# A change to a kernel

A Trainium2 kernel in raw Bass. Each change is traced through the code before it is run; then its result is given, and at the end why.

## The inputs

From the reference program:

~~~python
kernel_name = 'mk_xattn_ffn_d2_seqx_r8_e7f5ba'
~~~

The reference program's inputs, by name, type and shape:

~~~text
x: float32 [16, 128, 256]
ctx_2048: float32 [16, 128, 256]
mask_Bx1x2048_fk1: float32 [16, 1, 256]
L0_xattn_ssm_kernel: float32 [16, 256]
L0_xattn_D: float32 [16]
L0_ffn_gate_w: float32 [1024, 256]
L0_ffn_gate_b: float32 [1024]
L0_ffn_val_w: float32 [1024, 256]
L0_ffn_val_b: float32 [1024]
L0_ffn_out_w: float32 [256, 1024]
L0_ffn_out_b: float32 [256]
L1_xattn_Wq: float32 [128, 128]
L1_xattn_bq: float32 [128]
L1_xattn_Wk: float32 [128, 128]
L1_xattn_bk: float32 [128]
L1_xattn_Wv: float32 [128, 128]
L1_xattn_bv: float32 [128]
L1_ffn_Wc: float32 [512, 256]
L1_ffn_temperature: float32 []
L1_ffn_genes: float32 [512, 32]
L1_ffn_Wd: float32 [256, 32]
L1_ffn_Wu: float32 [256, 32]
L1_ffn_norm_w: float32 [256]
L1_ffn_scale: float32 []
~~~

## The kernel

This version passes the check below. Parts that the changes do not touch are left out, as marked.

~~~python
from contextlib import ExitStack
import concourse.bass as bass
from concourse import mybir
F32 = mybir.dt.float32
BF16 = mybir.dt.bfloat16
U32 = mybir.dt.uint32
ALU = mybir.AluOpType
ACT = mybir.ActivationFunctionType
AX = mybir.AxisListType
P = 128
MAGIC = 12582912.0
LN_EPS = 1e-5
# ... lines 13 to 26 left out
def build(nc, a, out):
    B, C, L = a["x"].shape
    H, HD = a["ssm"].shape[0], C // a["ssm"].shape[0]
    HID = a["gate_w"].shape[0]
    G, GD = a["genes"].shape
    KL, KH, KG = L // P, HID // P, G // P
# ... lines 33 to 43 left out
    assert C == P and L == 2 * P and HD == 8 and K_ALL <= HALF and KG * GD == P
# ... lines 45 to 50 left out
    with ExitStack() as ctx:
# ... lines 52 to 55 left out
        pairs = [ctx.enter_context(nc.psum_tensor(f"pair{i}", [P, 1024], F32)) for i in range(2)]
        banks = [pair[:, 512 * i:512 * (i + 1)] for pair in pairs for i in range(2)]
        banks += [ctx.enter_context(nc.psum_tensor(f"bank{i}", [P, 512], F32)) for i in range(4, 8)]
        ident = sb("ident", [P, P])
        ident16 = sb("ident16", [P, P], BF16)
        half_neg = sb("half_neg", [P, 16])
        wgvT = sb("wgvT", [P, KL, 2 * HID], BF16)
        woT = sb("woT", [P, KH, L], BF16)
        wqkvT = sb("wqkvT", [P, 3, P])
        wcT = sb("wcT", [P, KL, G])
        wduT = sb("wduT", [P, 2 * L])
        genes = sb("genes", [P, KG, GD])
# ... lines 68 to 72 left out
        ones16 = sb("ones16", [P, P], BF16)
# ... lines 74 to 84 left out
        wdu_raw = sb("wdu_raw", [P, 2, 2, KG, GD])
# ... lines 86 to 127 left out
        def ring(n, tile, shape, dt=F32):
            return [inside(tile, shape, dt) for _ in range(n)]
# ... lines 130 to 138 left out
        den32 = [sb(f"den32_{k}", [P, 32]) for k in range(2)]
        x1 = ring(2, "ctx_all", [P, L])
        x1b = ring(2, "ctx_all", [P, L])
        xq = ring(2, "ctx_all", [P, L])
        xqT = inside("ctx_all", [P, KL, P], BF16)
        s6T = inside("ctx_all", [P, P], BF16)
        xn2 = inside("ctx_all", [P, L])
        hqT = inside("ctx_all", [P, KH, P], BF16)
        x2 = inside("ctx_all", [P, 6, L])
        selectors = inside("ctx_all", [P, 2, 4 * HD])
        tanh_g = inside("w_raw", [P, 512])
        val = ring(2, "w_raw", [P, 512])
        hid = inside("w_raw", [P, HID])
        QS = ring(3, "w_raw", [P, GRP, L], BF16)
        ctx_b += ring(NC - 2, "w_raw", [P, L])
        qk = inside("w_int0", [P, 2, L])
        qk_rest = inside("w_int0", [P, 2, L])
        qk_parts = [inside(f"w_int{k + 1}", [P, 3, 2, L], BF16) for k in range(2)]
        neg_max = inside("w_int1", [P, KL, H])
        nm_rest = inside("w_int1", [P, KL, H])
        nm_parts = inside("w_int1", [P, KL, 2, 3, GRP], BF16)
        nm_rows = inside("w_int2", [P, L], BF16)[0:6 * GRP, :]
        exprT = inside("w_int2", [P, P])
        probs = ring(4, "cT", [P, 2, L * KL])
        o_quad = [inside("qT", [P, 4, L]), kv_pair[:].rearrange("p k r j i -> p (k r j i)").rearrange("p (q l) -> p q l", l=L)]
        o_nat = ring(2, "qT", [P, L])
        o_den = ring(2, "qT", [P, L])
        x3 = ring(3, "qT", [P, L])
        xr = ring(3, "qT", [P, L])
        xrT = inside("qT", [P, KL, P])
        down = inside("qT", [P, L])
        logits = ring(2, "toep", [P, G])
        left = inside("toep", [P, G])
        e_all = inside("toep", [P, G])
        e_left = inside("toep", [P, G])
        w_top = inside("toep", [P, G])
        wT = inside("toep", [P, KG, P])
        dx = inside("toep", [P, L])
        dxu = inside("toep", [P, L])
        res = [sb(f"res{k}", [P, L]) for k in range(2)]
        best = sb("best", [P, TOPK])
        best_e = sb("best_e", [P, TOPK])
        made = {}
        def s(name):
            if name not in made:
                made[name] = ctx.enter_context(nc.semaphore(name))
            return made[name]
        (MEAN1, VAR1, RSTD1, NM1, MEAN2, VAR2, RSTD2, NM2, MEAN3, VAR3, RSTD3, NM3, QX, SX, SG, KAPPA, QH, RH, SH, SO,
         NB, WS, RS, R0) = range(24)
        def col(b, n, m=1):
            return st[:, b % 2, n:n + m]
        bank16 = [b[:].bitcast(BF16) for b in banks]
        M, SC, O, X5, X6, X7 = pairs[0], pairs[1], banks[4], banks[5], banks[6], banks[7]
        tops = [slice(HALF * j, HALF * j + K_MAX) for j in range(2)]
        stacks = [slice(HALF * j, HALF * j + K_ALL) for j in range(2)]
        turn5, turn6, turn7, turn_o = {}, {}, {}, {}
        LAST = B - 1
# ... lines 196 to 201 stand in the diff
        @block.tensor
        def _(pe):
            pe.wait_ge(s("ident_ready"), 1)
            pe.sem_inc(s("ident_ready"), -1)
            def sequence(n):
                kind, at = SEQUENCES[n]
                if kind == "x":
                    pe.wait_ge(s("xn_ready"), at + 1)
                    batches = [x_all[:, 2 * at + b, :] for b in range(2)]
                else:
                    pe.wait_ge(s("mirrored"), at + 1)
                    batches = [res[b][:] for b in range(2)]
                if n >= 2:
                    pe.wait_ge(s(f"seq_T{n % 2}_taken"), n // 2)
                for b in range(2):
                    for sh in range(KL):
                        to = (KL * b + sh) * P
                        mm = pe.transpose(banks[6 + n % 2][:, to:to + P], batches[b][:, sh * P:(sh + 1) * P], ident[:])
                mm.then_inc(s(f"seq_T{n % 2}_ready"), 1)
            def convolve(u):
                q, h = u // H, u % H
                pe.wait_ge(s("kv_ready"), u + 1)
                if u >= 2:
                    pe.wait_ge(s("conv_free"), u - 1)
                rhs = kv[u % 2].rearrange("p (s b) j i -> p s (b j i)", b=QB)
                bank, n = banks[2 + u % 2], QB * HD * HD
                for lh in range(KL):
                    for sh in range(lh + 1):
                        mm = pe.matmul(bank[:, lh * n:(lh + 1) * n], toep[:, h, (lh - sh) * P:(lh - sh + 1) * P],
                                       rhs[:, sh, :], start=(sh == 0), stop=(sh == lh))
                mm.then_inc(s("conv_ready"), 1)
            def later_convolve(m, j):
                u = H + PER * m + j
                if m >= 0 and u < UNITS:
                    convolve(u)
            def weights_T(n):
                pe.wait_ge(s("w_int_ready"), n + 1)
                for half in range(2):
                    if n:
                        pe.wait_ge(s("w_T_taken"), 2 * n + half - 1)
                    for m in range(8):
                        if n < 2:
                            at = (4 * half + m % 4) * L + (m // 4) * P
                        else:
                            at = (m % 2) * HID + (4 * half + m // 2) * P
                        mm = pe.transpose(bank16[half][:, m * P:(m + 1) * P], w_int[n][:, at:at + P], ident16[:])
                    mm.then_inc(s("w_T_ready"), 1)
            def in_weights(m, n):
                if m == 0:
                    weights_T(n)
            def out_weights(m):
                if m == 0:
                    weights_T(2)
            def projection_weights(m):
                if m != 0:
                    return
                pe.wait_ge(s("small_ready"), 1)
                pe.wait_ge(s("w_T_taken"), 6)
                for n in range(3):
                    pe.transpose(banks[0][:, n * P:(n + 1) * P], small_raw[:, n, :], ident[:])
                pe.wait_ge(s("mask_rows_in"), 16)
                for k in range(KL):
                    pe.transpose(banks[0][:, 3 * P + k * B:3 * P + (k + 1) * B], mask_rows[:, k * P:(k + 1) * P], ident[0:B, 0:B])
                for n in range(2):
                    for k in range(2):
                        mm = pe.transpose(banks[1][:, (2 * n + k) * P:(2 * n + k + 1) * P],
                                          wdu_raw[:, n, k].rearrange("p r g -> p (r g)"), ident[:])
                mm.then_inc(s("w_T_ready"), 1)
            def choice_weights(m):
                if m != 0:
                    return
                pe.wait_ge(s("w_T_taken"), 7)
                for dk in range(KL):
                    for k in range(KG):
                        mm = pe.transpose(banks[dk][:, k * P:(k + 1) * P], wc_raw[:, k, dk * P:(dk + 1) * P], ident[:])
                mm.then_inc(s("w_T_ready"), 1)
            for n in range(4):
                sequence(n)
            for u in range(H):
                if u in TOEP_AT:
                    pe.wait_ge(s(f"toep{TOEP_AT.index(u)}_in"), 16)
                convolve(u)
                if u == GAMMA_AT:
                    pe.wait_ge(s("ones_ready"), 1)
                    pe.wait_ge(s("abs_sum_ready"), 1)
                    pe.matmul(X5[:, 0:3], ones[:], abs_sum[:], start=True, stop=True).then_inc(s("gamma_sum_ready"), 1)
                if 2 <= u < 2 + len(SEQUENCES) - 4:
                    sequence(u + 2)
            def take5(*user):
                if turn5:
                    pe.wait_ge(s("x5_free"), len(turn5))
# ... lines 293 to 298 stand in the diff
                else:
                    pe.wait_ge(s("seq_T0_taken"), B // 2)
                turn6[user] = len(turn6) + 1
            def take7(*user):
                if turn7:
                    pe.wait_ge(s("x7_free"), len(turn7))
                else:
                    pe.wait_ge(s("seq_T1_taken"), B // 2)
                turn7[user] = len(turn7) + 1
            def take_o(*user):
                if turn_o:
                    pe.wait_ge(s("o_free"), len(turn_o))
                turn_o[user] = len(turn_o) + 1
            def transpose_y(b):
                if not live(b):
                    return
                pe.wait_ge(s("terms_summed"), H * (b // QB + 1))
                take7("y", b)
                for sh in range(KL):
                    mm = pe.transpose(X7[:, sh * P:(sh + 1) * P], yT[:, b // QB, sh, b % QB, :], ident[:])
                mm.then_inc(s("y_T_ready"), 1)
            def transpose_xq(b):
                if not live(b):
                    return
                pe.wait_ge(s("xq_ready"), b + 1)
                pe.wait_ge(s("s6_ready"), b + 1)
                take5("xq", b)
                for n in range(KL):
                    pe.transpose(X5[:, n * P:(n + 1) * P], xq[b % 2][:, n * P:(n + 1) * P], ident[:])
                pe.transpose(bank16[5][:, 2 * L:2 * L + P], s6[b % 2][:], ident16[:]).then_inc(s("xqT_filled"), 1)
            def ffn_in(bank, at):
                for k in range(KL):
                    pe.matmul(bank[:], xqT[:, k, :], wgvT[:, k, at:at + 512], start=(k == 0), stop=False)
                return pe.matmul(bank[:], s6T, b6[:, at:at + 512], start=False, stop=True)
            def gate(b, half):
                if not live(b):
                    return
                if b == 0 and half == 0:
                    pe.wait_ge(s("b6_loaded"), 16 * (2 * NT + 3))
                    pe.wait_ge(s("w_T_taken"), 4)
                take5("gate", b, half)
                ffn_in(X5, 512 * half).then_inc(s("gate_ready"), 1)
            def value(b, half):
                if not live(b):
                    return
                take6("value", b, half)
                ffn_in(X6, HID + 512 * half).then_inc(s("value_ready"), 1)
            def transpose_hidden(b):
                if not live(b):
                    return
                take5("hid", b)
                take6("hid", b)
                for half, bank in enumerate((X5, X6)):
                    pe.wait_ge(s("hq_ready"), 2 * b + half + 1)
                    for m in range(4):
                        n = 4 * half + m
                        mm = pe.transpose(bank[:, m * P:(m + 1) * P], hid[:, n * P:(n + 1) * P], ident[:])
                    mm.then_inc(s("hidT_filled"), 1)
            def ffn_product(b):
# ... lines 358 to 361 left out
                take5("ffn", b)
                for k in range(KH):
                    if k == KH // 2:
                        pe.wait_ge(s("x6_free"), turn6["hid", b])
                    mm = pe.matmul(X5[:, 0:L], hqT[:, k, :], woT[:, k, :], start=(k == 0), stop=(k == KH - 1))
# ... lines 367 to 377 left out
            def project_v(b):
# ... lines 379 to 384 left out
                take7("v", b)
                pe.matmul(X7[:, 0:KL * C], ones16[:], bv3[:].unsqueeze(1).broadcast_to([P, KL, C]), start=True, stop=False)
                for sh in range(KL):
                    cols = slice(sh * P, (sh + 1) * P)
                    mm = pe.matmul(X7[:, cols], ctx_b[b % NC][:, cols], wqkvT[:, 2, :], start=False, stop=(sh == KL - 1))
                mm.then_inc(s("v_bank_ready"), 1)
            def maxima(b, g):
                if not live(b):
                    return
                if b == 0 and g == 0:
                    pe.wait_ge(s("w_T_taken"), 8)
                if g == 0:
                    pe.wait_ge(s(f"qs{b % 3}_loaded"), 16 * 8 * (b // 3 + 1))
                if b or g:
                    pe.wait_ge(s("max_free"), GRP * b + g)
                for th in range(KL):
                    for j in range(2):
                        rows, at = tops[j], 2 * L * j + th * L
                        mm = pe.matmul(M[:, at:at + L], QS[b % 3][rows, g, th * P:(th + 1) * P], KS[b % 3][rows, g, :],
                                       start=True, stop=True)
                mm.then_inc(s("max_ready"), 1)
            def scores(b, g):
                if not live(b):
                    return
                if b == 0 and g == 0:
                    pe.wait_ge(s("conv_free"), UNITS)
                if g == 0:
                    pe.wait_ge(s(f"max_rows{b % 2}_loaded"), 32 * (b // 2 + 1))
                if b == LAST:
                    pe.wait_ge(s("max_free"), GRP * B)
                if b or g:
                    pe.wait_ge(s("scores_free"), GRP * b + (max(g - 1, 0) if b == LAST else g))
                for sh in range(KL):
                    for j in range(2):
                        rows, at = stacks[j], 2 * L * j + sh * L
                        mm = pe.matmul(score_bank(b, g)[:, at:at + L], KS[b % 3][rows, g, sh * P:(sh + 1) * P], QS[b % 3][rows, g, :],
                                       start=True, stop=True)
                mm.then_inc(s("scores_ready"), 1)
            def values(b, q):
                if not live(b):
                    return
                if q == 0:
                    pe.wait_ge(s("x7_free"), turn7["v", b])
                pe.wait_ge(s("scores_free"), GRP * b + 2 * q + 2)
                take_o("values", b, q)
                for sh in range(KL):
                    for jj in range(4):
                        mm = pe.matmul(O[32 * jj:32 * jj + 32, 0:L], v_aug[b % 2][:, sh, 4 * q + jj, :],
                                       probs[(2 * q + jj // 2) % 4][:, jj % 2, sh * L:(sh + 1) * L], start=(sh == 0), stop=(sh == 1))
                mm.then_inc(s("o_ready"), 1)
            def gather_attention(b, q):
                if b != LAST:
                    return
                if q == 0:
                    take6("attention", b)
                    pe.wait_ge(s("selectors_ready"), 2)
                pe.wait_ge(s("o_free"), turn_o["values", b, q])
                to = slice(32 * q, 32 * q + 32)
                pe.matmul(X6[to, L:2 * L], selectors[:, 1], o_quad[b % 2][:, q, :],
                          start=True, stop=True)
                pe.matmul(X6[to, 0:L], selectors[:, 0], o_quad[b % 2][:, q, :], start=True, stop=True
                          ).then_inc(s("attention_gathered"), 1)
# ... lines 447 to 456 stand in the diff
                pe.wait_ge(s("nm_parts_ready"), b + 1)
                take_o("maxima", b)
                for th in range(KL):
                    at = th * P
                    mm = pe.transpose(bank16[4][0:6 * GRP, at:at + P],
                                      nm_parts[:, th].rearrange("p j n g -> p (j n g)"), ident16[:])
                mm.then_inc(s("nm_T_ready"), 1)
            def transpose_xr(b):
# ... lines 465 to 503 stand in the diff
            for m in range(18):
                maxima(m - 7, 0)
                transpose_maxima(m - 8)
                gate(m - 2, 0)
                logits_product(m - 10)
                maxima(m - 7, 1)
                value(m - 2, 0)
                later_convolve(m - 2, 0)
                transpose_y(m)
                later_convolve(m - 2, 1)
                in_weights(m, 0)
                in_weights(m, 1)
                gate(m - 2, 1)
                scores(m - 8, 0)
                later_convolve(m - 2, 2)
                out_weights(m - 1)
                value(m - 2, 1)
                maxima(m - 7, 2)
                transpose_weights(m - 11)
                scores(m - 8, 1)
                later_convolve(m - 2, 3)
                project_qk(m - 5)
                projection_weights(m - 1)
                maxima(m - 7, 3)
                scores(m - 8, 2)
                transpose_xq(m - 1)
                later_convolve(m - 2, 4)
                values(m - 8, 0)
                scores(m - 8, 3)
                maxima(m - 7, 4)
                expressed(m - 11)
                scores(m - 8, 4)
                values(m - 8, 1)
                later_convolve(m - 2, 5)
                maxima(m - 7, 5)
                scores(m - 8, 5)
                down_up(m - 11)
                ffn_product(m - 3)
                scores(m - 8, 6)
                maxima(m - 7, 6)
                choice_weights(m - 2)
                later_convolve(m - 2, 6)
                values(m - 8, 2)
                scores(m - 8, 7)
                maxima(m - 7, 7)
                later_convolve(m - 2, 7)
                transpose_hidden(m - 2)
                transpose_xr(m - 9)
                values(m - 8, 3)
                project_v(m - 6)
            for m in range(18, B + 11):
                gate(m - 2, 0)
                maxima(m - 7, 0)
                transpose_maxima(m - 8)
                logits_product(m - 10)
                maxima(m - 7, 1)
# ... lines 560 to 574 left out
                expressed(m - 11)
# ... lines 576 to 580 left out
                down_up(m - 11)
# ... lines 582 to 597 left out
        def _(sp):
# ... lines 599 to 646 left out
            sp.dma_start(genes[:], a["genes"].rearrange("(k p) c -> p k c", p=P)).then_inc(s("genes_in"), 16)
# ... lines 648 to 677 left out
            def load_x(b):
                if not live(b):
                    return
                if b >= 2:
                    sp.wait_ge(s("x7_free"), turn7["y", b - 2])
# ... lines 683 to 739 left out
            def write_attention(b):
                if not live(b) or b == LAST:
# ... lines 742 to 749 left out
            def load_attention(b):
                if not live(b) or b == LAST:
# ... lines 752 to 761 left out
            def write_inverses(b):
                if not live(b) or b == LAST:
# ... lines 764 to 767 left out
            def spread_inverses(b):
                if not live(b) or b == LAST:
# ... lines 770 to 806 left out
        def _(pool):
            pool.memset(ident[:], 0.0)
# ... lines 809 to 812 left out
            for m in (ident, ident16):
# ... lines 814 to 838 left out
            def clear_operands():
# ... lines 840 to 843 left out
                pool.memset(ones16[:], 1.0)
# ... lines 845 to 930 left out
            def add_output_bias(b):
                if not live(b):
                    return
                pool.wait_ge(s("x7_free"), turn7["y", b])
                if b >= 2:
                    pool.wait_ge(s("x5_free"), turn5["ffn", b - 2])
# ... lines 937 to 961 left out
            def gate_times_value(b, half):
# ... lines 963 to 965 left out
                pool.wait_ge(s("x5_free"), turn5["gate", b, half])
# ... lines 967 to 998 left out
            def make_selectors(b):
                if b != LAST:
                    return
                by_head = ident[:].rearrange("p (j e) -> p j e", e=32)
# ... lines 1003 to 1005 left out
            def add_attention(b):
                if not live(b) or b == LAST:
# ... lines 1008 to 1013 left out
            def normalise_x3(b):
# ... lines 1015 to 1017 left out
                normalise(b, x3[b % 3], xr[b % 3], MEAN3, RSTD3, 1.0 + RMS_EPS, RMS_EPS * LN_EPS, 3, "xr_ready")
            def chosen_weights(b):
                if not live(b) or b == LAST:
# ... lines 1021 to 1024 left out
                pool.tensor_tensor(w_top, e_all, e_left, ALU.subtract).then_inc(s("w_ready"), 1)
            def down_times_xr(b):
                if not live(b) or b == LAST:
                    return
                pool.wait_ge(s("down_ready"), b + 1)
                if b >= 1:
                    pool.wait_ge(s("x7_free"), turn7["down_up", b - 1])
                pool.tensor_tensor(dx, down, xr[b % 3], ALU.mult).then_inc(s("dx_ready"), 1)
            def final_sum(b):
                if not live(b) or b == LAST:
                    return
                pool.wait_ge(s("x7_free"), turn7["down_up", b])
# ... lines 1037 to 1081 left out
        def _(act):
            def copy_query(n):
                i = SEQUENCES.index(("x", n))
                act.wait_ge(s(f"seq_T{i % 2}_ready"), i // 2 + 1)
                act.activation(qT[:, n // 2, :, 2 * n % QB:2 * n % QB + 2, :].rearrange("p s b c -> p b s c"),
                               banks[6 + i % 2][:].rearrange("p (b s c) -> p b s c", b=2, c=C), ACT.Copy
# ... lines 1088 to 1091 left out
            def mirror_context(n):
# ... lines 1093 to 1096 left out
                for b in range(2):
                    mm = act.activation(res[b][:].rearrange("p (k l) -> p k l", l=P),
                                        ctx_all[:, 2 * n + b, :].rearrange("p (k l) -> p k l", l=P)[:, :, ::-1], ACT.Copy)
# ... lines 1100 to 1123 left out
            def round_weights(n):
                act.activation(w_raw[:, n, :], w_raw[:, n, :], ACT.Copy, scale=inv_gammas[:, n:n + 1], bias=MAGIC)
# ... lines 1126 to 1128 left out
            def copy_weights(n):
                for half in range(2):
                    act.wait_ge(s("w_T_ready"), 2 * n + half + 1)
                    src = bank16[half][:, :].rearrange("p (k c) -> p k c", c=P)
                    if n < 2:
                        for dk in range(KL):
                            dst = wgvT[:, dk, HID * n + 512 * half:HID * n + 512 * (half + 1)]
                            mm = act.activation(dst.rearrange("p (k c) -> p k c", c=P), src[:, 4 * dk:4 * dk + 4, :], ACT.Copy)
                    else:
                        dst = woT[:, 4 * half:4 * half + 4, :].rearrange("p k (o c) -> p (k o) c", c=P)
                        mm = act.activation(dst, src, ACT.Copy)
# ... lines 1140 to 1143 left out
            def copy_projection_weights(m):
# ... lines 1145 to 1147 left out
                act.activation(wqkvT[:, 0, :], banks[0][:, 0:P], ACT.Copy, scale=QK_SCALE)
                act.activation(wqkvT[:, 1:3, :].rearrange("p n c -> p (n c)"), banks[0][:, P:3 * P], ACT.Copy)
                act.activation(mask_cols[:].rearrange("p k b -> p (k b)"), banks[0][:, 3 * P:3 * P + KL * B], ACT.Copy)
                act.wait_ge(s("clear_act"), 1)
                act.activation(wduT[:], banks[1][:], ACT.Copy).then_inc(s("w_T_taken"), 1)
            def copy_choice_weights(m):
# ... lines 1154 to 1156 left out
                for dk in range(KL):
                    mm = act.activation(wcT[:, dk, :], banks[dk][:], ACT.Copy, scale=norm_cols[:, dk:dk + 1])
# ... lines 1159 to 1174 left out
            def copy_xqT(b):
# ... lines 1176 to 1178 left out
                act.activation(xqT.rearrange("p k t -> p (k t)"), X5[:, 0:L], ACT.Copy, bias=-MAGIC)
                act.activation(s6T, bank16[5][:, 2 * L:2 * L + P], ACT.Copy).then_inc(s("x5_free"), 1)
            def tanh_gate(b, half):
                if not live(b):
                    return
                act.wait_ge(s("gate_ready"), 2 * b + half + 1)
                act.activation(tanh_g, X5[:], ACT.Tanh, scale=col(b, SG)).then_inc(s("tanh_ready"), 1)
            def copy_value(b, half):
                if not live(b):
                    return
                act.wait_ge(s("value_ready"), 2 * b + half + 1)
                if b >= 1:
                    act.wait_ge(s("hid_ready"), 2 * b + half - 1)
                act.activation(val[half], X6[:], ACT.Copy).then_inc(s("x6_free"), 1)
            def quantise_hidden(b):
                if not live(b):
                    return
                act.wait_ge(s("sh_ready"), b + 1)
                for half in range(2):
                    cols = slice(512 * half, 512 * (half + 1))
                    act.activation(hid[:, cols], hid[:, cols], ACT.Copy, scale=col(b, SH), bias=MAGIC
                                   ).then_inc(s("hq_ready"), 1)
            def copy_hidden_T(b, half):
                if not live(b):
                    return
                bank, free = ((X5, "x5_free"), (X6, "x6_free"))[half]
                act.wait_ge(s("hidT_filled"), 2 * b + half + 1)
                act.activation(hqT[:, 4 * half:4 * half + 4, :].rearrange("p k t -> p (k t)"), bank[:], ACT.Copy,
                               bias=-MAGIC).then_inc(s(free), 1)
            def value_operand(b):
                if not live(b):
                    return
                act.wait_ge(s("v_bank_ready"), b + 1)
                if b >= 2:
                    act.wait_ge(s("o_ready"), 4 * (b - 1))
                for k in range(KL):
                    mm = act.activation(v_aug[b % 2][:, k, :, 0:HD], X7[:, k * C:(k + 1) * C].rearrange("p (h d) -> p h d", d=HD),
                                        ACT.Copy, scale=mask_cols[:, k, b:b + 1])
                mm.then_inc(s("x7_free"), 1)
            def copy_max_rows(b):
                if not live(b):
                    return
                act.wait_ge(s("nm_T_ready"), b + 1)
                if b >= 1:
                    act.wait_ge(s(f"max_rows{(b - 1) % 2}_loaded"), 32 * ((b - 1) // 2 + 1))
                act.activation(nm_rows, bank16[4][0:6 * GRP, 0:L], ACT.Copy).then_inc(s("o_free"), 1)
            def exps(b, g):
                if not live(b):
                    return
                done = 4 * b + g // 2 - 1
                act.wait_ge(s("scores_ready"), GRP * b + g + 1)
                if g % 2 == 0 and done >= 1:
                    act.wait_ge(s("o_ready"), done)
                act.activation(probs[g % 4].rearrange("p j l -> p (j l)"), score_bank(b, g)[:], ACT.Exp).then_inc(s("scores_free"), 1)
            def collect(b, q):
                if not live(b):
                    return
                act.wait_ge(s("o_ready"), 4 * b + q + 1)
                if q == 0 and b >= 2:
                    act.wait_ge(s(f"o{b % 2}_written"), 64 * (b // 2))
                act.activation(o_quad[b % 2][:, q, :], O[:, 0:L], ACT.Copy).then_inc(s("o_free"), 1)
            def copy_xrT(b):
# ... lines 1241 to 1254 stand in the diff
                act.wait_ge(s("nb_ready"), b + 1)
                if b >= 1:
                    act.wait_ge(s("w_ready"), b)
                act.activation(e_all, logits[b % 2], ACT.Exp, bias=col(b, NB), scale=temp_scale[:, 0:1])
            def exp_left(b):
                if not live(b):
                    return
                if b == LAST:
                    act.wait_ge(s("best_found"), 4 * (b + 1))
                else:
                    act.wait_ge(s("best_struck"), 4 * (b + 1))
                    act.activation(e_left, left, ACT.Exp, bias=col(b, NB), scale=temp_scale[:, 0:1])
                act.activation(best_e[:], best[:], ACT.Exp, bias=col(b, NB), scale=temp_scale[:, 0:1],
                               accum_out=col(b, WS)).then_inc(s("exs_ready"), 1)
            def copy_wT(b):
# ... lines 1270 to 1281 stand in the diff
                act.wait_ge(s("down_up_filled"), b + 1)
                act.wait_ge(s("rs_ready"), b + 1)
                if b >= 1:
                    act.wait_ge(s("dx_ready"), b)
                act.activation(down, X7[:, 0:L], ACT.Tanh, scale=col(b, RS)).then_inc(s("down_ready"), 1)
            for m in range(18):
                copy_xqT(m - 3)
                exps(m - 10, 3)
                collect(m - 10, 0)
                copy_projection_weights(m - 4)
                exps(m - 10, 4)
                copy_exprT(m - 13)
                collect(m - 10, 1)
                exps(m - 10, 5)
                quantise_hidden(m - 4)
                tanh_down(m - 13)
                exps(m - 10, 6)
                collect(m - 10, 2)
                exps(m - 10, 7)
                exp_logits(m - 12)
                copy_xrT(m - 11)
                copy_hidden_T(m - 4, 0)
                collect(m - 10, 3)
                copy_hidden_T(m - 4, 1)
                value_operand(m - 8)
                copy_max_rows(m - 9)
                tanh_gate(m - 3, 0)
                exp_left(m - 12)
                copy_logits(m - 11)
                copy_value(m - 3, 0)
                tanh_gate(m - 3, 1)
                exps(m - 9, 0)
                copy_value(m - 3, 1)
                copy_out_weights(m)
                exps(m - 9, 1)
                copy_wT(m - 12)
                copy_choice_weights(m - 4)
                exps(m - 9, 2)
            for m in range(18, B + 13):
                exps(m - 10, 3)
                collect(m - 10, 0)
                exps(m - 10, 4)
                copy_exprT(m - 13)
                collect(m - 10, 1)
                copy_xqT(m - 3)
                exps(m - 10, 5)
                tanh_down(m - 13)
                exps(m - 10, 6)
                quantise_hidden(m - 4)
                exps(m - 10, 7)
                collect(m - 10, 2)
                exp_logits(m - 12)
                copy_xrT(m - 11)
                collect(m - 10, 3)
                copy_hidden_T(m - 4, 0)
                copy_hidden_T(m - 4, 1)
                value_operand(m - 8)
# ... lines 1339 to 1350 left out
        def _(dve):
# ... lines 1352 to 1405 left out
            for u in range(H):
# ... lines 1407 to 1412 left out
                if u == GAMMA_AT:
                    dve.wait_ge(s("gamma_sum_ready"), 1)
                    dve.tensor_scalar(gammas[:], X5[:, 0:3], 1.0 / (HID * L), 1e-5, ALU.mult, ALU.max)
# ... lines 1416 to 1437 left out
            def first_sum(b):
# ... lines 1439 to 1445 left out
                dve.tensor_tensor(x1[b % 2], X7[:, 0:L], x_b[b % 2][:], ALU.add).then_inc(s("x7_free"), 1)
            def gather_x1(b):
                if not live(b):
                    return
                dve.wait_ge(s("x7_free"), turn7["y", b])
# ... lines 1451 to 1474 left out
            def open_gate(b, half):
# ... lines 1476 to 1480 left out
                dve.scalar_tensor_tensor(hid[:, 512 * half:512 * (half + 1)], tanh_g, 1.0, X5[:], ALU.add, ALU.mult
                                         ).then_inc(s("x5_free"), 1)
# ... lines 1483 to 1505 left out
            def second_sum(b):
# ... lines 1507 to 1513 left out
                dve.scalar_tensor_tensor(x2[:, b % 6, :], X5[:, 0:L], col(b, SO), x1b[b % 2], ALU.mult, ALU.add
                                         ).then_inc(s("x5_free"), 1)
            def gather_x2(b):
                if not live(b):
                    return
                dve.wait_ge(s("x5_free"), turn5["ffn", b])
# ... lines 1520 to 1538 left out
                    return
                if g == 0 and b >= 1:
                    dve.wait_ge(s("nm_parts_ready"), b)
                dve.wait_ge(s("max_ready"), GRP * b + g + 1)
                dve.tensor_reduce(neg_max[:, :, 2 * g:2 * g + 2].rearrange("p t j -> p j t"),
                                  M[:].rearrange("p (j t s) -> p j t s", t=KL, s=L), AX.X, ALU.max, negate=True
                                  ).then_inc(s("max_free"), 1)
            def inverse_denominators(b):
                if not live(b) or b == LAST:
                    return
                k = b % 2
                dve.wait_ge(s(f"den{k}_loaded"), 16 * (b // 2 + 1))
                dve.reciprocal(den32[k][:], den32[k][:]).then_inc(s("den_inverted"), 1)
            def mask_denominators(b):
                if not live(b) or b == LAST:
                    return
                k = b % 2
                if b == 0:
                    dve.wait_ge(s("mask32_in"), 16 * H)
                dve.wait_ge(s("den_inverted"), b + 1)
                dve.tensor_tensor(den32[k][:], den32[k][:], mask32_all[:, b, :], ALU.mult).then_inc(s("den_ready"), 1)
            def attention_masked(b):
                if b != LAST:
                    return
                k = b % 2
                dve.wait_ge(s("attention_gathered"), 4)
                dve.wait_ge(s("x3_ready"), b - 1)
                dve.tensor_tensor(o_nat[k], X6[:, 0:L], mask_b[b % NC][:], ALU.mult).then_inc(s("attention_scaled"), 1)
            def attention_inverses(b):
                if b != LAST:
                    return
                dve.wait_ge(s("attention_gathered"), 4)
                dve.wait_ge(s("x3_ready"), b - 1)
                dve.reciprocal(o_den[b % 2], X6[:, L:2 * L]).then_inc(s("attention_scaled"), 1)
            def attention_scaled(b):
                if b != LAST:
                    return
                k = b % 2
                dve.wait_ge(s("attention_scaled"), B - 1 + 2)
                dve.tensor_tensor(o_nat[k], o_nat[k], o_den[k], ALU.mult).then_inc(s("attention_scaled"), 1)
            def attention_added(b):
                if b != LAST:
                    return
                dve.wait_ge(s("attention_scaled"), B - 1 + 3)
                dve.wait_ge(s("res_ready"), b - 2)
                dve.tensor_tensor(x3[b % 3], x2[:, b % 6, :], o_nat[b % 2], ALU.add).then_inc(s("x3_ready"), 1)
            def gather_x3(b):
                if not live(b):
                    return
                dve.wait_ge(s("x3_ready"), b + 1)
                gather(b, 2, x3[b % 3], "var3_ready")
            def moments_x3(b):
                if not live(b):
                    return
                if b >= 2:
                    dve.wait_ge(s("xr_ready"), b - 1)
                moments_of(b, 2, MEAN3, "var3_ready")
# ... lines 1596 to 1602 stand in the diff
            def top_bias(b):
                if not live(b):
                    return
                dve.wait_ge(s("best_found"), 4 * b + 1)
                dve.tensor_scalar(col(b, NB), best[:, 0:1], temp_scale[:, 0:1], -1.0, ALU.mult, ALU.mult).then_inc(
                    s("nb_ready"), 1)
            def top_strike(b, r):
                if not live(b):
                    return
                dve.wait_ge(s("best_found"), 4 * b + r + 1)
                dve.match_replace(left, best[:, 8 * r:8 * r + 8], logits[b % 2] if r == 0 else left, GONE
                                  ).then_inc(s("best_struck"), 1)
            def top_next(b, r):
                if not live(b):
                    return
                dve.wait_ge(s("best_struck"), 4 * b + r)
                dve.max(best[:, 8 * r:8 * r + 8], left).then_inc(s("best_found"), 1)
            def inverse_weight_sum(b):
                if not live(b):
                    return
                dve.wait_ge(s("exs_ready"), b + 1)
                dve.reciprocal(col(b, RS), col(b, WS)).then_inc(s("rs_ready"), 1)
            def choose_last(b):
                if b != LAST:
                    return
                dve.wait_ge(s("exs_ready"), b + 1)
                dve.wait_ge(s("best_struck"), 4 * (b + 1))
                dve.wait_ge(s("wT_filled"), b)
                dve.scalar_tensor_tensor(w_top, left, GONE, e_all, ALU.is_le, ALU.mult).then_inc(s("w_ready"), 1)
            def up_times_xr(b):
                if b != LAST:
                    return
                dve.wait_ge(s("rs_ready"), b + 1)
                dve.wait_ge(s("down_up_filled"), b + 2)
                dve.wait_ge(s("res_ready"), b)
                dve.scalar_tensor_tensor(dxu, X5[:, 0:L], col(b, RS), xr[b % 3], ALU.mult, ALU.mult).then_inc(
                    s("x5_free"), 1)
            def times_down(b):
                if b != LAST:
                    return
                dve.wait_ge(s("down_ready"), b + 1)
                dve.wait_ge(s("x5_free"), turn5["up", b])
                dve.tensor_tensor(dxu, dxu, down, ALU.mult).then_inc(s("dx_ready"), 1)
            def last_sum(b):
                if b != LAST:
                    return
                dve.wait_ge(s("dx_ready"), b + 1)
                dve.wait_ge(s(f"res{b % 2}_out"), 16 * (b // 2))
                dve.tensor_tensor(res[b % 2][:], dxu, x3[b % 3], ALU.add).then_inc(s("res_ready"), 1)
            def down_times_up(b):
                if not live(b) or b == LAST:
                    return
                dve.wait_ge(s("dx_ready"), b + 1)
                if b >= 1:
                    dve.wait_ge(s("res_ready"), b)
                dve.scalar_tensor_tensor(dxu, X7[:, L:2 * L], col(b, RS), dx, ALU.mult, ALU.mult).then_inc(
                    s("x7_free"), 1)
# ... lines 1660 to 1763 left out
_IN = dict(x="x", ctx_2048="ctx", mask_Bx1x2048_fk1="mask", L0_xattn_ssm_kernel="ssm", L0_xattn_D="d",
# ... lines 1765 to 1767 left out
           L1_ffn_genes="genes", L1_ffn_Wd="wd", L1_ffn_Wu="wu", L1_ffn_norm_w="norm_w", L1_ffn_scale="scale")
# ... lines 1769 to 1787 left out
~~~

## The check

Each version is built for the chip and then run in the instruction-level simulator with its race detector on. The run must end, and the outputs must be finite and agree with the reference within bounds. A version can fail by a data race, a semaphore race, a deadlock, NaN or inf, wrong values, a read of memory that it has not written, or a refusal by the build. The simulator fills memory that was never written with NaN and refuses most reads of bytes that still belong to an earlier tile. The race detector takes semaphore waits and drains, with what follows from them, as order. Queue order serves between TensorE's matmuls and transposes, except in the row-tile case below; on another engine it does not order a compute instruction's write after an earlier compute instruction's read, whatever the distance. It also counts as data races, when nothing orders them, two engines on one PSUM bank and 32-partition quadrant, reads included; two matmuls from different row tiles of one tiling mode into one bank and quadrant; and two Pool instructions in which different Q7 cores both read or both write the same 16 partitions, the cores being counted from each operand's start partition. A wait on an engine's compute instruction covers its earlier compute instructions. Most reads of SBUF or PSUM bytes last written under another tensor's name are refused, padding included.

## Change 1, to the kernel above

~~~diff
--- before.py
+++ after.py
@@ -196,6 +196,10 @@
         sc_banks = (SC, M)
         def live(b):
             return 0 <= b < B
+        def end_bank(b):
+            return X5 if b == LAST else X7
+        def end_free(b):
+            return "x5_free" if b == LAST else "x7_free"
         def score_bank(b, g):
             return sc_banks[g % 2] if b == LAST else SC
         block = ctx.enter_context(nc.Block())
@@ -293,6 +297,11 @@
                 else:
                     pe.wait_ge(s("gammas_ready"), 1)
                 turn5[user] = len(turn5) + 1
+            def take_end(user, b):
+                if b == LAST:
+                    take5(user, b)
+                else:
+                    take7(user, b)
             def take6(*user):
                 if turn6:
                     pe.wait_ge(s("x6_free"), len(turn6))
@@ -447,10 +456,8 @@
             def keep_busy(b, k):
                 if b != LAST:
                     return
-                if k == 0:
-                    pe.wait_ge(s("x5_free"), turn5["ffn", b])
-                for _ in range((22, 34)[k]):
-                    pe.matmul(X5[:], ones16[:], wgvT[:, 0, 0:512], start=True, stop=True)
+                for _ in range((20, 22)[k]):
+                    pe.matmul(O[:], ones16[:], wgvT[:, 0, 0:512], start=True, stop=True)
             def transpose_maxima(b):
                 if not live(b):
                     return
@@ -465,39 +472,40 @@
                 if not live(b):
                     return
                 pe.wait_ge(s("xr_ready"), b + 1)
-                take7("xr", b)
+                take_end("xr", b)
                 for n in range(KL):
-                    mm = pe.transpose(X7[:, n * P:(n + 1) * P], xr[b % 3][:, n * P:(n + 1) * P], ident[:])
+                    mm = pe.transpose(end_bank(b)[:, n * P:(n + 1) * P], xr[b % 3][:, n * P:(n + 1) * P], ident[:])
                 mm.then_inc(s("xrT_filled"), 1)
             def logits_product(b):
                 if not live(b):
                     return
-                take7("logits", b)
+                take_end("logits", b)
                 for k in range(KL):
-                    mm = pe.matmul(X7[:], xrT[:, k, :], wcT[:, k, :], start=(k == 0), stop=(k == KL - 1))
+                    mm = pe.matmul(end_bank(b)[:], xrT[:, k, :], wcT[:, k, :], start=(k == 0), stop=(k == KL - 1))
                 mm.then_inc(s("logits_filled"), 1)
             def transpose_weights(b):
                 if not live(b):
                     return
                 pe.wait_ge(s("w_ready"), b + 1)
-                take7("weights", b)
+                take_end("weights", b)
                 for k in range(KG):
-                    mm = pe.transpose(X7[:, k * P:(k + 1) * P], w_top[:, k * P:(k + 1) * P], ident[:])
+                    mm = pe.transpose(end_bank(b)[:, k * P:(k + 1) * P], w_top[:, k * P:(k + 1) * P], ident[:])
                 mm.then_inc(s("wT_filled"), 1)
             def expressed(b):
                 if not live(b):
                     return
-                take7("expressed", b)
+                take_end("expressed", b)
                 for k in range(KG):
-                    mm = pe.matmul(X7[GD * k:GD * (k + 1), 0:P], genes[:, k, :], wT[:, k, :], start=True, stop=True)
+                    mm = pe.matmul(end_bank(b)[GD * k:GD * (k + 1), 0:P], genes[:, k, :], wT[:, k, :], start=True, stop=True)
                 mm.then_inc(s("expr_filled"), 1)
             def down_up(b):
                 if not live(b):
                     return
-                take7("down_up", b)
                 if b != LAST:
+                    take7("down_up", b)
                     pe.matmul(X7[:], exprT, wduT[:], start=True, stop=True).then_inc(s("down_up_filled"), 1)
                     return
+                take7("down", b)
                 pe.matmul(X7[:, 0:L], exprT, wduT[:, 0:L], start=True, stop=True).then_inc(s("down_up_filled"), 1)
                 take5("up", b)
                 pe.matmul(X5[:, 0:L], exprT, wduT[:, L:2 * L], start=True, stop=True).then_inc(s("down_up_filled"), 1)
@@ -1241,14 +1249,16 @@
                 if not live(b):
                     return
                 act.wait_ge(s("xrT_filled"), b + 1)
-                act.activation(xrT.rearrange("p k t -> p (k t)"), X7[:, 0:L], ACT.Copy).then_inc(s("x7_free"), 1)
+                if b == LAST:
+                    act.wait_ge(s("logits_filled"), b)
+                act.activation(xrT.rearrange("p k t -> p (k t)"), end_bank(b)[:, 0:L], ACT.Copy).then_inc(s(end_free(b)), 1)
             def copy_logits(b):
                 if not live(b):
                     return
                 act.wait_ge(s("logits_filled"), b + 1)
                 if b >= 2:
                     act.wait_ge(s("best_struck"), 4 * (b - 2) + 1)
-                act.activation(logits[b % 2], X7[:], ACT.Copy).then_inc(s("x7_free"), 1)
+                act.activation(logits[b % 2], end_bank(b)[:], ACT.Copy).then_inc(s(end_free(b)), 1)
             def exp_logits(b):
                 if not live(b):
                     return
@@ -1270,12 +1280,16 @@
                 if not live(b):
                     return
                 act.wait_ge(s("wT_filled"), b + 1)
-                act.activation(wT.rearrange("p k t -> p (k t)"), X7[:], ACT.Copy).then_inc(s("x7_free"), 1)
+                if b == LAST:
+                    act.wait_ge(s("expr_filled"), b)
+                act.activation(wT.rearrange("p k t -> p (k t)"), end_bank(b)[:], ACT.Copy).then_inc(s(end_free(b)), 1)
             def copy_exprT(b):
                 if not live(b):
                     return
                 act.wait_ge(s("expr_filled"), b + 1)
-                act.activation(exprT, X7[:, 0:P], ACT.Copy).then_inc(s("x7_free"), 1)
+                if b == LAST:
+                    act.wait_ge(s("down_up_filled"), b)
+                act.activation(exprT, end_bank(b)[:, 0:P], ACT.Copy).then_inc(s(end_free(b)), 1)
             def tanh_down(b):
                 if not live(b):
                     return
@@ -1596,7 +1610,7 @@
             def top_first(b):
                 if not live(b):
                     return
-                dve.wait_ge(s("x7_free"), turn7["logits", b])
+                dve.wait_ge(s(end_free(b)), (turn5 if b == LAST else turn7)["logits", b])
                 if b >= 1:
                     dve.wait_ge(s("exs_ready"), b)
                 dve.max(best[:, 0:8], logits[b % 2]).then_inc(s("best_found"), 1)
~~~

### Trace

1. The diff, in order.
- Helpers: `end_bank(b)` is X5 for LAST and X7 otherwise. `end_free(b)` is the matching semaphore name.
- PE helper `take_end` calls `take5(user, b)` for LAST, else `take7(user, b)`.
- `keep_busy`: loses its `x5_free` wait, target moves from X5 to O (`banks[4]`), counts go from 22/34 to 20/22.
- `transpose_xr`, `logits_product`, `transpose_weights`, `expressed`: LAST writes X5.
- `down_up`: for LAST the key in `turn7` becomes `("down", b)`.
- ACT `copy_xrT`, `copy_logits`, `copy_wT`, `copy_exprT`: LAST reads X5 and increments `x5_free`. Three gain a wait: `logits_filled`, `expr_filled`, `down_up_filled`, each at b.
- DVE `top_first`: waits on `x5_free` with `turn5` for LAST.

2. Names and keys. `end_bank` reads X5 and X7, which are bound a few lines above it. `take_end("logits", b)` calls `take5("logits", b)`, so `turn5` gets the tuple key `("logits", b)`, the one that `top_first` looks up. The PE block is traced before ACT and DVE, so the key exists. For the lost keys: `down_times_xr` and `final_sum` return on LAST, and `down_times_xr(b)` asks for `down_up` of b-1, at most LAST-1. No printed line asks `turn7` for a LAST key that vanished.

3. Tickets on X5. Does every new ticket have exactly one release? The PE takes ffn(LAST) at m = LAST+3 = B+2, and all gate, hid and xq tickets are earlier. Then xr(LAST) is taken at m = B+8, logits at B+9, weights, expressed and up at B+10. With N tickets through ffn(LAST), xr waits `x5_free >= N`, logits N+1, weights N+2, expressed N+3, up N+4. Releases come from `second_sum`, `copy_xrT`, `copy_logits`, `copy_wT`, `copy_exprT`; `up_times_xr` makes N+5, which `times_down` awaits as `turn5["up", b]`. One for one. Each increment needs the preceding one through the PE's wait, so no threshold can be met by another increment.

4. Tickets on X7. Tickets xr, logits, weights and expressed of LAST disappear, and so do their four releases. At B+9 the PE takes weights(LAST-1): `len(turn7)` now ends at down_up(LAST-2), taken at B+8 and released by `down_times_up(LAST-2)`. Expressed and down_up of LAST-1 follow. `take7("down", LAST)` at B+10 waits for all, including the release by `down_times_up(LAST-1)`. X7 is thus free before the last down product overwrites it.

5. X7 used to serialise LAST against LAST-1 in SBUF too. Is xrT overwritten while `logits_product(LAST-1)` reads it? The new wait `logits_filled >= b` with b = LAST means batches 0 to LAST-1 have incremented, once each on the last matmul. TensorE matmuls complete in program order per the Trainium skill's TensorE page, so both reads are over.

6. wT: `copy_wT(LAST)` against `expressed(LAST-1)`. `expr_filled >= b` covers that batch's four matmuls. exprT: `copy_exprT(LAST)` against `down_up(LAST-1)`. `down_up_filled` gets one increment per batch before LAST, so value b is LAST-1's product. Batch LAST adds two, but the first of these needs exprT itself. All three reused tiles are ordered.

7. logits ring: `copy_logits(LAST)` overwrites the slot of LAST-2. DVE reads are covered by `best_struck >= 4*(b-2)+1`. The ACT read in `exp_logits(LAST-2)` is on the same engine, where queue order is not enough. The PE waited `w_ready >= LAST-1` in `transpose_weights(LAST-2)` at m = B+8, before `logits_product(LAST)` at B+9, and `copy_logits(LAST)` waits for that product. That weight computation consumes e_all from `exp_logits(LAST-2)`. This path does not run through the changed tickets.

8. Other tail tiles. `choose_last` writes w_top after `wT_filled >= b`, so `transpose_weights(LAST-1)` has read it. e_all waits `w_ready >= b`; best and left wait `exs_ready >= b` in `top_first`; down waits `dx_ready >= b`; dxu waits `res_ready >= b`. None leaned on the X7 chain.

9. Could the new ACT waits close a cycle? `copy_xrT(LAST)` needs the PE's logits(LAST-1) at B+8, which precedes the PE's transpose of xr(LAST) in that same m by the printed pattern. `copy_wT(LAST)` needs expressed(LAST-1) at B+9, before `transpose_weights(LAST)` at B+10. `copy_exprT(LAST)` needs down_up(LAST-1) at B+9, before expressed(LAST). Every added wait is for PE work queued ahead of what the ACT already waits on, so the PE never needs the ACT item in return. No cycle.

10. Bank conflicts and operands on X5. `expressed` writes 32-partition column slices with K = 128; four slices fill 128 partitions before ACT reads `[:, 0:P]`. They are column tiles, not row tiles. Each ACT read waits for a filled semaphore, and each next PE write waits for the release. `up_times_xr` waits `down_up_filled >= b+2`, the up product. ACT meanwhile reads X7 in `tanh_down`, a different bank.

11. `keep_busy` on O with no wait. Does it collide with `collect(LAST, q)`, an ACT read of O? `gather_attention(LAST, q)` has the PE wait `o_free >= turn_o["values", b, q]`; q = 3 is the last O ticket, since `transpose_maxima(LAST)` comes earlier in the order. After that wait O has no further reader, and the results are never read. The call sites are in lines left out; if a call preceded gather 3, the writes would race with `collect`. The filler bridges the gap before `transpose_xr(LAST)`, whose input depends on the gathered attention, so the printed lines favour a call after it. The second call on O needs nothing more. Operands ones16 and wgvT were already consumed by earlier PE work, and a `[P, 512]` fp32 output is one bank.

12. Removing filler from X5 takes away writes that could have trampled xr or logits there, which is consistent with the move.

13. Weighing. Tickets balance, the three reused SBUF tiles have their own waits, and no cycle appears. The riskiest new access is the unguarded filler into O, closed by `pe.wait_ge(s("o_free"), turn_o["values", b, q])` at q = 3, subject to the unprinted call position. The forecast is a pass, with a data race as the remaining risk.

Verdict before the run: it passes the check (chance of passing: 84 in 100).

### Result

The version failed with a data race.

~~~text
RaceCondition: Single-core race (core 0)
WRITE(w_int2) without proper synchronization with prior op READ(w_int2) which is PE instruction #2756, but this WRITE is only synchronized with PE instructions through #2755.
Prior Instruction I-3898 :  PE Matmult wait:S[x7_free]>=107 out=[dt.float32@bank7_set:[[512, 128], [1, 256]]] in=[dt.float32@wduT_set:[[512, 128], [1, 256]], dt.float32@w_int2_set+896:[[1024, 128], [1, 128]]] start_tensor_calc=True stop_tensor_calc=True tile_size=(128, 128) tile_position=(0, 0)  update:S[down_up_filled]++1
Current Instruction I-7432 : ACT Activation wait:S[down_up_filled]>=15 out=[dt.float32@w_int2_set+896:[[1024, 128], [1, 128]]] in=[dt.float32@bank5_set:[[512, 128], [1, 128]], 0, 1, 0] func=ActivationFunctionType.Copy  update:S[x5_free]++1
~~~

## Trying a fix

The write is `copy_exprT(LAST)`: it reads bank5 and waits `down_up_filled >= 15`, so LAST is 15. The prior read is not batch 14's product: its output is 256 columns wide and waits `x7_free >= 107`. The printed takes give seven X7 tickets for each of 15 batches plus y and v of LAST, 107, so it is LAST's down product, the reader of that very copy. Formerly its `take7` counted the copy's release. Now `end_free(b)` sends that release to `x5_free`, and `take7("down", b)` misses it; `take5("up", b)` comes only afterwards. The down product can therefore read exprT first. A repair can make it wait for expressed's X5 release. Moving `take5("up", b)` ahead does so; xrT and wT users already call `take5`.

~~~diff
--- before.py
+++ after.py
@@ -507,6 +507,6 @@
                     return
                 take7("down", b)
+                take5("up", b)
                 pe.matmul(X7[:, 0:L], exprT, wduT[:, 0:L], start=True, stop=True).then_inc(s("down_up_filled"), 1)
-                take5("up", b)
                 pe.matmul(X5[:, 0:L], exprT, wduT[:, L:2 * L], start=True, stop=True).then_inc(s("down_up_filled"), 1)
             for m in range(18):
~~~

Both products of LAST now follow `x5_free` through the expressed ticket, hence `copy_exprT(LAST)`. Ticket numbers and keys stay as they were. No cycle arises: that copy needs only LAST's expressed product and batch 14's `down_up`, both queued earlier on the PE. The users of xrT and wT keep their own X5 waits. What remains is a second fault hidden behind this one, likeliest at the unprinted `keep_busy` calls on O; a pass is well favoured. Chance of passing: 90 in 100.

The patched version passed the check.

The run confirms that the down product of LAST lacked a wait on `x5_free`, and shows no further fault behind it, the filler on O included; the patched version was not run on a chip. The patch cures the fault. `take5("up", b)` only moves up by one matmul, and its ticket number is unchanged. The latest ticket it waits for is expressed's, which that product needs anyway, so the move adds no order beyond the one required.

## Why change 1 failed

The rule, from the Trainium skill's architecture overview, is that engines run in parallel and are ordered only through semaphores. Before the change, `take7("down_up", b)` served two ends with one wait: it showed that the bank was free and that `exprT` was filled. Without the second, a chip could multiply the previous batch's `exprT` and give a wrong last output (not run).

The trace in hindsight. Step 4 concluded from `take7("down", LAST)` that "X7 is thus free before the last down product overwrites it", which holds for the bank. It did not ask which wait had made `exprT` ready.

Step 5 asked what X7 had serialised in SBUF, but looked only at batch LAST-1's reads. Step 6 called the three tiles ordered after checking that one direction, previous reader before new copy. Its remark that "the first of these needs exprT itself" took a data dependency for an order that no wait made, and step 13 built on it.

The other direction, copy before new reader, holds for xrT and wT through `take_end("logits", b)` and `take_end("expressed", b)`. For exprT, step 3 had the clue: the wait that follows expressed's release belongs to "up", and `down_up` prints `take5("up", b)` after the first matmul. Step 9 looked only for cycles.

Step 11 left the filler into O conditional on its call position; the patched version keeps that filler and passes.

To carry over. When a bank's release moves to another semaphore, list every consumer that used the old ticket wait as proof that the copied SBUF tile was ready, and check that each has, before its first read, a wait ordered after the copy, on the new semaphore or on another.
